# A change to a kernel

A Trainium2 kernel in raw Bass. Each change is traced through the code before it is run; then its result is given, and at the end why.

## The inputs

The reference program's inputs, by name, type and shape:

~~~text
L0_attn_x: float32 [4, 512, 128]
L0_attn_w_qkv: float32 [384, 128]
L0_attn_b_qkv: float32 [384]
L0_attn_w_out: float32 [128, 128]
L0_attn_b_out: float32 [128]
L0_ffn_Wg: float32 [128, 8]
L0_ffn_W1: float32 [8, 128, 256]
L0_ffn_b1: float32 [8, 256]
L0_ffn_W2: float32 [8, 256, 128]
L0_ffn_b2: float32 [8, 128]
L0_c: float32 [4, 128]
L0_wmod: float32 [128, 768]
L1_attn_Wq: float32 [128, 128]
L1_attn_Wk: float32 [128, 128]
L1_attn_Wv: float32 [128, 128]
L1_attn_Wo: float32 [128, 128]
L1_attn_bo: float32 [128]
L1_attn_betas: float32 [1, 4, 1, 1]
L1_attn_mem: float32 [4, 32, 32]
L1_attn_z: float32 [4, 32, 1]
L1_ffn_Wqkv: float32 [6, 128, 3072]
L1_ffn_q_scale: float32 [6, 64]
L1_ffn_k_scale: float32 [6, 64]
L1_ffn_Wo: float32 [6, 1024, 128]
L1_ffn_ln_g: float32 [6, 128]
L1_ffn_ln_b: float32 [6, 128]
L1_ffn_W1: float32 [6, 128, 682]
L1_ffn_b1: float32 [6, 682]
L1_ffn_W2: float32 [6, 341, 128]
L1_ffn_b2: float32 [6, 128]
L1_c: float32 [4, 128]
L1_wmod: float32 [128, 768]
~~~

## The kernel

This version passes the check below. Parts that the changes do not touch are left out, as marked.

~~~python
import math
from contextlib import ExitStack
import numpy as np
import concourse.bass as bass
from concourse import mybir
F32 = mybir.dt.float32
F32R = mybir.dt.float32r
BF16 = mybir.dt.bfloat16
ALU = mybir.AluOpType
ACT = mybir.ActivationFunctionType
AX = mybir.AxisListType
P = 128
# ... lines 13 to 20 left out
DEPTH, HL, DL, WIN = 6, 16, 64, 32
INNER = HL * DL
PAIRS = HL // 2
# ... lines 24 to 27 left out
G = P // GW
# ... lines 29 to 31 left out
def shape_constants():
# ... lines 33 to 39 left out
    i = (p % WIN)[:, None]
    j = np.arange(2 * WIN)[None, :]
    ok = (i <= j) & (j <= i + WIN)
    first = ok & ~((p[:, None] < WIN) & (j < WIN))
    wmask = np.stack([np.where(ok, 0.0, BIG), np.where(first, 0.0, BIG)], 1).astype(f)
    half = np.arange(0, DL, 2, dtype=f)
    inv_freq = f(1.0) / f(10000.0) ** (half / f(DL))
# ... lines 47 to 49 left out
    base = (half + f(0.4 * DL)) / f(1.4 * DL)
    power = (t - S // 2) / f(WIN // 2)
    sc = base[None, :] ** power[:, None]
    sc = np.concatenate([sc, sc], -1)
    sign = np.where(np.arange(DL) < DL // 2, -1.0, 1.0).astype(f)
# ... lines 55 to 57 left out
    rot = rot.reshape(4, T, P, DL).transpose(2, 0, 1, 3).astype(f)
    rev = np.broadcast_to(np.arange(NE, 0, -1, dtype=f), (P, T, NE))
# ... lines 60 to 63 left out
class Chain:
    def __init__(self, eng, sem, base=0):
        self.eng, self.sem, self.base, self.n = eng, sem, base, 0
    def do(self, ins):
        self.mark(ins)
        self.settle()
    def mark(self, ins):
        ins.then_inc(self.sem, 1)
# ... lines 72 to 80 left out
def build(nc, ins, out):
    ctx = ExitStack()
    with ctx:
        def sb(name, shape, dt=F32):
            return ctx.enter_context(nc.sbuf_tensor(name, shape, dt))
        def here():
            return (nc.sbuf_base + 31) // 32 * 32
        def sem(name):
            return ctx.enter_context(nc.semaphore(name))
# ... lines 90 to 94 left out
        wmask = sb("wmask", [P, 2, 2 * WIN])
        rot = sb("rot", [P, 4, T, DL])
# ... lines 97 to 122 left out
        wo = sb("wo", [P, PAIRS, P])
# ... lines 124 to 126 left out
        qks = sb("qks", [P, 2, DEPTH + 1, DL])
        lcol = sb("lcol", [P, DEPTH, 9])
        rtab = sb("rtab", [P, 4, T, DL])
# ... lines 130 to 183 left out
        setup.at = pt_at
# ... lines 185 to 215 left out
        ss = a.take(2, 2 * HL).rearrange("p k (h u) -> p k h u", u=2)
        rr = a.take(2, HL)
        rl = a.take(2, HL)
        rs = a.take(2, HL)
        Vt = a.take(T, INNER)
        qT = a.take(PAIRS, P)
        kT = a.take(PAIRS, WIN + S)
        Tm = a.take(HL, 2 * WIN)
        E0 = a.take(HL, 2 * WIN)
        mx = a.take(HL)
        sm = a.take(HL)
        ri = a.take(HL)
        PT = a.take(PAIRS, P)
# ... lines 229 to 231 left out
        V2 = slab[:, 0:G * INNER].rearrange("p (b w f) -> p b w f", b=2, w=G)
        Ex = (E0, slab[:, G * INNER:(G + 1) * INNER].rearrange("p (h k) -> p h k", k=2 * WIN))
# ... lines 234 to 238 left out
        oo = ctx.enter_context(nc.psum_tensor("oo", [P, 2, S], F32))
# ... lines 240 to 242 left out
        AUX = oo[:, 1]
# ... lines 244 to 247 left out
        ld_q, ld_k, ld_v, ld_wo, ld_ff = sem("ld_q"), sem("ld_k"), sem("ld_v"), sem("ld_wo"), sem("ld_ff")
# ... lines 249 to 280 left out
        qk_tr, qk_cp, sc_mm, t_sub, e_exp, ri_ok = (
            sem("qk_tr"), sem("qk_cp"), sem("sc_mm"), sem("t_sub"), sem("e_exp"), sem("ri_ok"))
        e_tr, en_ok = sem("e_tr"), sem("en_ok")
# ... lines 284 to 299 left out
        NORM_AT = {n_: i for i, n_ in enumerate(NORMS)}
        ENTERED = {n_: i for i, n_ in enumerate(n_ for n_ in NORMS if n_[0] != "A")}
        NORM_BANKS = {n_: (sc[:, 1], oo[:, 1]) for n_ in NORMS}
        for b_ in range(B):
            NORM_BANKS["A", b_] = (None, AUX)
            NORM_BANKS["D", b_] = (oo[:, 0], oo[:, 1])
# ... lines 306 to 308 left out
        NORM_BANKS["C", 3] = (oo[:, 0], oo[:, 1])
        LN_COLS = {"A": (CA, SA), "B": (CB, SB), "C": (6 + CA, 6 + SA), "D": (6 + CB, 6 + SB)}
        FFB = (oo, tr, oo)
        WOB = (sc[:, 0], oo[:, 1])
        LD_W = (ld_q, ld_k, ld_v)
        LNB_BANKS = (oo[:, 0], tr[:, 0])
# ... lines 315 to 319 left out
        NB = DEPTH * B
        NTILE = NB * T
# ... lines 322 to 336 left out
        TX, TA, TZ, MY, MZ = NTILE - 3, NTILE - 2, NTILE - 1, NB - 2, NB - 1
        LAST_FF = {MY: (pj, tr, pj), MZ: (pj, sc, oo)}
# ... lines 339 to 341 left out
        def _(sp):
            def load(dst, src, late=0):
                sp.dma_start(dst, src, allow_slow_non_contiguous=True).then_inc((ld_const, ld_mid, ld_late)[late], 16)
                N_CONST.append(late)
            x_v = ins["L0_attn_x"].rearrange("b (t p) k -> b p t k", p=P)
            def load_x(b):
                sp.dma_start(rows(b), x_v[b]).then_inc(ld_x[b], 16)
            load(ident[:, :], ins["ident"])
            load_x(0)
            for k in range(2):
                load(cT[:, k, :], ins[f"L{k}_c"].rearrange("b k -> k b"))
            for k in range(2):
                load(wmod[:, k, :], ins[f"L{k}_wmod"])
            load(wnat[:, 0:3, :], ins["L0_attn_w_qkv"].rearrange("(a n) k -> n a k", a=3))
            for k, n in enumerate(("L0_attn_w_out", "L1_attn_Wq", "L1_attn_Wk", "L1_attn_Wv", "L1_attn_Wo")):
                load(wnat[:, 3 + k, :], ins[n])
            load(beta[:, 0, :], ins["L1_attn_betas"].rearrange("a h b c -> (a h b c)").partition_broadcast(P))
            sp.wait_ge(zeroed, 1)
            for j in range(2):
                for c in range(3):
                    load(bst[c * GW:(c + 1) * GW, 0, j, :],
                         ins["L0_attn_b_qkv"][j * P:(j + 1) * P].rearrange("(g r) -> r g", g=G), 1)
            load(bv[:, :], ins["L0_attn_b_qkv"][2 * P:3 * P].partition_broadcast(P), 1)
            load(bout[:, 0:1], ins["L0_attn_b_out"].unsqueeze(1), 1)
            load(bout[:, 1:2], ins["L1_attn_bo"].unsqueeze(1), 1)
            load(hm[:, :], ins["hm"], 1)
            load(alibi, ins["alibi"], 1)
            for b in range(1, B):
                load_x(b)
            load(wg[:, :], ins["L0_ffn_Wg"], 2)
            load(mw1, ins["L0_ffn_W1"].rearrange("e k h -> k e h"), 2)
            load(mw2, ins["L0_ffn_W2"].rearrange("e (c k) n -> k e c n", c=2), 2)
            for c in range(2):
                load(mb1[:, :, c], ins["L0_ffn_b1"][:, c * P:(c + 1) * P].rearrange("e k -> k e"), 2)
            load(mb2[:, :], ins["L0_ffn_b2"], 2)
            load(rev[:, :, :], ins["rev"], 2)
            load(causal, ins["causal"], 2)
            sp.wait_ge(zeroed, 3)
            for h in range(H1):
                load(memz[h * D1:(h + 1) * D1, h * D1:(h + 1) * D1], ins["L1_attn_mem"][h], 2)
                load(memz[h * D1:(h + 1) * D1, P + h:P + h + 1], ins["L1_attn_z"][h], 2)
            load(wmask[:, :, :], ins["wmask"], 2)
            load(rot[:, :, :, :], ins["rot"], 2)
            load(qks[:, 0, 0:DEPTH, :], ins["L1_ffn_q_scale"].partition_broadcast(P), 2)
            load(qks[:, 1, 0:DEPTH, :], ins["L1_ffn_k_scale"].partition_broadcast(P), 2)
            for k, n in enumerate(("L1_ffn_ln_g", "L1_ffn_ln_b", "L1_ffn_b2")):
                load(lcol[:, :, k], ins[n].rearrange("l k -> k l"), 2)
            for k, (o, n) in enumerate(CH):
# ... lines 390 to 396 stand in the diff
                             ins["L1_ffn_Wqkv"][l:l + 1, :, k * INNER:(k + 1) * INNER]
# ... lines 398 to 405 stand in the diff
                             ).then_inc(ld_ff, 16)
                for k, (o, n) in enumerate(CH):
                    sp.dma_start(w2[0:n, k, :],
                                 ins["L1_ffn_W2"][l:l + 1, o:o + n, :].rearrange("a k n -> (a k) n")
                                 ).then_inc(ld_ff, 16)
            def windows(g, t):
                sp.wait_ge(v_cp, g * 2 + 2)
                wait(sp, o_mm, g - 1)
                for u in range(2):
                    f = slice(u * S, (u + 1) * S)
                    for w in range(1, G):
                        sp.dma_start(V2[u * DL:(u + 1) * DL, t % 2, w, :],
                                     Vt[(w - 1) * WIN:(w + 1) * WIN, t, f]).then_inc(v2_in[t % 2], 16)
                    sp.dma_start(V2[u * DL + WIN:(u + 1) * DL, t % 2, 0, :], Vt[0:WIN, t, f]
                                 ).then_inc(v2_in[t % 2], 16)
                    if t > 0:
                        sp.dma_start(V2[u * DL:u * DL + WIN, t % 2, 0, :], Vt[P - WIN:P, t - 1, f]
                                     ).then_inc(v2_in[t % 2], 16)
            def slot(s_):
                l, b, t, g = s_.l, s_.b, s_.t, s_.g
# ... lines 426 to 438 left out
            def gate_spread(b):
                sp.wait_ge(s_ev, b + 1)
                sp.dma_start(gate_mem[b], sT[0:NE, :]).then_inc(gate_out, 16)
                if b == 0:
                    sp.wait_ge(pv_done, B * H0 // 4)
                if b >= 2:
                    sp.wait_ge(m_sc, (b - 1) * NE)
                sp.wait_ge(gate_out, b * 16 + 16)
                for n in range(TURNED, NE):
                    sp.dma_start(gate_rows[:, b % 2, n - TURNED, :], gate_mem[b, n].partition_broadcast(P)
# ... lines 449 to 451 left out
            sp.wait_ge(scores, B * H0 * T + 3 * H1 * T)
            for k in range(3):
                sp.dma_start(wqkv[:, k, :], ins["L1_ffn_Wqkv"][0, :, k * INNER:(k + 1) * INNER]
                             ).then_inc(LD_W[k], 16)
            sp.wait_ge(pv_done, B // 2 * 10)
            wo_weights(0)
            ff_weights(0)
            sp.wait_ge(zeroed, 8)
            run_slots(slot)
            windows(TZ, T - 1)
            out_v = out.rearrange("b (t p) k -> b p t k", p=P)
            for b in range(B):
                sp.wait_ge(f_cp, b + 1)
                sp.dma_start(out_v[b], fout[:, b, :].rearrange("p (t k) -> p t k", k=P)).then_inc(st_out, 16)
            sp.wait_ge(st_out, 16 * B)
# ... lines 467 to 472 left out
        def _(pe):
            def mm(o, l, r, start=True, stop=True, **k):
                return nc.tensor.matmul(o, l, r, start=start, stop=stop, **k)
# ... lines 476 to 504 left out
            for k in range(2):
                for j in range(6):
                    last = mm(pj[:, 0, (6 * k + j) * B:(6 * k + j + 1) * B],
# ... lines 508 to 511 left out
            def stack(k, b, i, bank):
                mm(bank, wst[:, k, i % 2, i // 2, :], H(b)).then_inc(st_mm, 1)
            def value_rows(k, b, bank):
                for t in range(T):
                    last = mm(bank[:, t * P:(t + 1) * P], H(b)[:, t * P:(t + 1) * P], wT[:, 4 * k + 2, :])
# ... lines 517 to 525 left out
            def mem_query(b, bank):
                mm(bank, wT[:, 4, :], H(b)).then_inc(qk_mm, 1)
            def memory(b, banks):
                pe.wait_ge(elu_s, b + 1)
                for t in range(T):
                    last = mm(banks[t // 2][:, (t % 2) * (P + H1):(t % 2 + 1) * (P + H1)],
# ... lines 532 to 541 left out
            def out_project(k, b, bank):
                pe.wait_ge(of_ev, k * B + b + 1)
                mm(bank, wT[:, 4 * k + 3, :], OS[b % 2]).then_inc(prj, 1)
            def group_out(k, g):
                gb = places(k)[3]
                pe.wait_ge(o_copied, gb + g + 1)
                for t in range(T):
                    last = tp(oo[:, 0, t * P:(t + 1) * P], OTs[:, t * P:(t + 1) * P])
# ... lines 550 to 560 left out
            def weigh(k, g, i, lo, hi):
                nh = places(k)[0]
                for j in range(lo, hi):
                    for r in range(4):
                        h, q = 4 * g + r, slice(32 * r, 32 * r + 32)
                        last = mm(oo[q, 0, i * P:(i + 1) * P], VH[(h // nh + k) % 2][:, j, h % nh, :],
                                  PTh[:, h % PTR, BLK[i] + j, :], start=(j == 0), stop=(j == i),
                                  skip_group_check=True)
                if j == T - 1:
                    last.then_inc(pv_done, 1)
            def heads(k, h0, h1, each):
                nh, hb, sbs, gb = places(k)
                for h in range(h0, h1 + 2):
# ... lines 574 to 579 left out
                    for i in range(T):
                        if h < h1:
# ... lines 582 to 586 left out
                            mm(SBANK[n % 3][:, 0:(i + 1) * P], q_[:, i * P:(i + 1) * P],
# ... lines 588 to 612 left out
            def first_layer(h):
# ... lines 614 to 616 left out
                if b < B - 1:
# ... lines 618 to 629 left out
                    for f, i in enumerate(FILL.get(r, ())):
# ... lines 631 to 634 left out
                        stack(0, b + 1, i, oo[:, 0] if f else AUX)
                    if r == 12:
                        pe.wait_ge(o_tok, h // 4 - 1)
                        value_rows(0, b + 1, oo[:, 0])
# ... lines 639 to 656 left out
            def logits(b, bank):
                for t in range(T):
                    last = mm(bank[:, t * NE:(t + 1) * NE], H(b)[:, t * P:(t + 1) * P], wg[:, :])
                last.then_inc(lg_mm, 1)
            def up(j):
                b, n = divmod(j, NE)
                for c in range(2):
                    if j >= 1:
                        pe.wait_ge(m_relu, j * 2 - 1 + c)
                    mm(pj[:, c], mw1[:, n, c * P:(c + 1) * P], H(b)).then_inc(m_h, 1)
            def spread(j):
# ... lines 668 to 672 left out
                for t in range(T):
                    w = GATES[b % 2][:, t * NE + n:t * NE + n + 1].broadcast_to([P, P])
                    last = tp(tr[:, j % 2, t * P:(t + 1) * P], w)
                last.then_inc(m_bc, 1)
            def down(j):
                b, n = divmod(j, NE)
                if n == 0:
# ... lines 680 to 684 left out
                    mm(oo[:, 0], mb2[:, :], sT[0:NE, :], stop=False)
                pe.wait_ge(m_sc, j + 1)
                for c in range(2):
                    last = mm(oo[:, 0], mw2[:, n, c, :], hsc[:, j % 2, c, :], start=False,
                              stop=(n == NE - 1 and c == 1))
                last.then_inc(m_y, 1)
            def beside(b, n):
# ... lines 692 to 707 left out
                if b >= 2:
# ... lines 709 to 711 left out
                    if n == 3:
                        memory(b - 2, (sc[:, 1], oo[:, 1]))
# ... lines 714 to 745 left out
            def second_layer():
# ... lines 747 to 769 left out
                out_turn(1, 1, oo[:, 0])
# ... lines 771 to 774 left out
                out_project(1, 1, oo[:, 0])
# ... lines 776 to 799 left out
                for u in range(2):
                    mm(sc[:, u], ident[:, :], YT[:, 0:S])
# ... lines 802 to 824 left out
            def project(g, t, c):
# ... lines 826 to 829 left out
                x_, w_ = slice(t * P, (t + 1) * P), slice(c % 2 * S, (c % 2 + 1) * S)
                k = c // 2
                mm(pj[:, c % 2], xs_hi[:, x_], w_hi[k][:, w_], stop=False)
                mm(pj[:, c % 2], xs_hi[:, x_], w_lo[:, k, w_], start=False, stop=False)
                mm(pj[:, c % 2], xs_lo[:, x_], w_hi[k][:, w_], start=False).then_inc(pj_mm, 1)
            def turn(g, t, j):
                pe.wait_ge(qk_rdy, g * 2 + j // 2 + 1)
                for u in range(4):
                    pr = 4 * (j % 2) + u
                    last = tp(tr[:, j % 2, u * P:(u + 1) * P], ra[:, t % 2, j // 2, pr * P:(pr + 1) * P])
                last.then_inc(qk_tr, 1)
            def turn_probs(g, j):
                pe.wait_ge(en_ok, g + 1)
                for u in range(4):
                    pr = 4 * j + u
                    last = tp(tr[:, j, u * P:(u + 1) * P], Ex[g % 2][:, 2 * pr:2 * pr + 2, :])
                last.then_inc(e_tr, 1)
            def window_scores(g, t, i):
                pe.wait_ge(qk_cp, g * 4 + 3 + i)
                if i == 0:
                    pe.wait_ge(masked, g + 1)
                for pr in range(4 * i, 4 * i + 4):
                    for u in range(2):
                        d = slice(u * DL, (u + 1) * DL)
                        for w in range(G):
                            last = mm(sc[w * WIN:(w + 1) * WIN, u, pr * 2 * WIN:(pr + 1) * 2 * WIN],
                                      qT[d, pr, w * WIN:(w + 1) * WIN],
                                      kT[d, pr, t * P + w * WIN:t * P + (w + 2) * WIN],
                                      start=False, stop=True, skip_group_check=True)
                if i == 1:
                    last.then_inc(sc_mm, 1)
            def values(g, i):
                n, t = divmod(g, T)
                if i == 0:
                    pe.wait_ge(pt_cp, g * 2 + 2)
# ... lines 865 to 878 stand in the diff
                o, w = CH[k]
                mm(bank[0:w, 0], w1[:, DI + o:DI + o + w], hB)
                mm(bank[0:w, 1], w1[:, o:o + w], hB).then_inc(w1_mm, 1)
            def slot(s_):
                l, b, t, n, g = s_.l, s_.b, s_.t, s_.n, s_.g
                m1, m2 = s_.m1, s_.m2
                def turn_q():
                    for j in range(2):
                        if g >= 2:
                            pe.wait_ge(qk_cp, (g - 2) * 4 + 3 + j)
                        if t == 1 and m2 is not None and j == 0:
                            pe.wait_ge(lnb_out, m2 + 1)
                        if t == 2 and m2 is not None:
                            pe.wait_ge(ff_ev, m2 * FFC + 2)
                        turn(g - 1, t - 1, j)
                def turn_k():
                    for j in range(2):
                        if g >= 3:
                            pe.wait_ge(pt_cp, (g - 3) * 2 + j + 1)
                        else:
# ... lines 899 to 915 left out
                def wo_half(m, i):
                    pe.wait_ge(o_cp, (m * T + 2 + 2 * i) * 2)
                    half = slice(i * (S // 2), (i + 1) * (S // 2))
                    for p_ in range(PAIRS):
                        last = mm(WOB[i][:, half], wo[:, p_, :], oT[:, p_, half], start=(p_ == 0),
                                  stop=(p_ == PAIRS - 1))
                    if i == 0:
                        last = mm(sc[:, 0, S // 2:S], w_hi[0][:, 0:P], xs_hi[:, 0:S // 2], start=False,
                                  skip_group_check=True)
                    last.then_inc(wo_mm, 1)
                def ff_down(m):
                    pe.wait_ge(ff_ev, m * FFC + 3)
                    for k, (o, w) in enumerate(CH):
                        last = mm(oo[:, 0], w2[0:w, k, :], fa[0:w, k, :], start=(k == 0), stop=(k == FFC - 1))
                    last.then_inc(w2_mm, 1)
                if b == 0 and t == 0:
                    pe.wait_ge(wl_ok[0], l + 1)
                if t < 2:
                    pe.wait_ge(xs_l, n * 2 + t + 1)
                project(g, t, 0)
                project(g, t, 1)
                if g > 0:
                    crossing(g, 1)
                if t == 1 and m2 is not None:
                    pe.wait_ge(o_cp, (g - 3) * 2)
                    pe.wait_ge(lnb_out, m2 + 1)
                    if b == 2:
                        pe.wait_ge(ld_ff, l * 64 + 64)
                    ff_up(m2, 0, FFB[0])
                if t == 3 and m1 is not None:
                    wo_half(m1, 1)
                if g >= 1:
# ... lines 948 to 954 stand in the diff
                    pe.wait_ge(o_cp, (g - 3) * 2)
                    ff_down(m2)
                if b == 0 and t == 0:
                    pe.wait_ge(wl_ok[1], l + 1)
                project(g, t, 2)
                if g == 0:
                    crossing(g, 1)
                if g >= 3:
                    probs()
                project(g, t, 3)
                crossing(g, 2)
                if g >= 3:
                    banks_free()
                    values(g - 3, 0)
                if g >= 1:
                    turn_k()
                if g >= 3:
                    values(g - 3, 1)
                if t == 0 and m2 is not None:
                    pe.wait_ge(qk_cp, (g - 1) * 4 + 3)
# ... lines 975 to 1001 left out
            def last_out_project(i):
                half = slice(i * (S // 2), (i + 1) * (S // 2))
                for p_ in range(PAIRS):
                    last = mm(WOB[i][:, half], wo[:, p_, :], oT[:, p_, half], start=(p_ == 0),
                              stop=(p_ == PAIRS - 1))
                last.then_inc(wo_mm, 1)
            def last_down(m):
                for k, (o, w) in enumerate(CH):
                    pe.wait_ge(ff_ev, m * FFC + max(k, 1) + 1)
                    last = mm(LAST_DOWN[m], w2[0:w, k, :], fa[0:w, k, :], start=(k == 0), stop=(k == FFC - 1))
                last.then_inc(w2_mm, 1)
            def drain():
                for j in range(2):
                    pe.wait_ge(qk_cp, (TZ - 1) * 4 + 3 + j)
                    turn(TZ, T - 1, j)
                for j in range(2):
                    pe.wait_ge(qk_cp, TZ * 4 + j + 1)
# ... lines 1019 to 1021 left out
                for j in range(2):
                    pe.wait_ge(pt_cp, TX * 2 + j + 1)
                    turn(TZ, T - 1, 2 + j)
                values(TX, 1)
                pe.wait_ge(qk_cp, TZ * 4 + 3)
                norm_back(LNB, LNB_BANKS[1], MY)
                window_scores(TZ, T - 1, 0)
                window_scores(TZ, T - 1, 1)
                pe.wait_ge(lnb_out, MY + 1)
                for j in range(2):
                    turn_probs(TA, j)
                pe.wait_ge(v_cp, TZ * 2 + 2)
                ff_up(MY, 0, LAST_FF[MY][0])
                values(TA, 0)
                values(TA, 1)
                pe.wait_ge(t_sub, TZ + 1)
                pe.wait_ge(o_cp, TA * 2)
                last_out_project(0)
                final(0)
                for j in range(2):
                    pe.wait_ge(pt_cp, TA * 2 + j + 1)
                    turn_probs(TZ, j)
                values(TZ, 0)
                values(TZ, 1)
# ... lines 1046 to 1054 left out
                norm_in(LNB, oo[:, 0], xsF)
# ... lines 1056 to 1066 left out
        def _(ve):
# ... lines 1068 to 1078 left out
            def ln_apply(sems, bank, k):
                ve.wait_ge(sems[2], k + 1)
                for t in range(T):
                    last = v.tensor_scalar(xn[:, t, :], bank[:, t * P:(t + 1) * P], mv[:, t, 0:1],
                                           rstd[:, t:t + 1], ALU.subtract, ALU.mult)
# ... lines 1084 to 1104 left out
            v.tensor_tensor(cw[:, 2], cw[:, 0], cT[:, :, :], ALU.mult).then_inc(silu_d, 1)
            ch.do(v.tensor_scalar(beta[:, 2, :], beta[:, 1, :], 1.0, None, ALU.add))
            ch.do(v.reciprocal(beta[:, 1, :], beta[:, 2, :]))
            ch.do(v.tensor_scalar(beta[:, 2, :], beta[:, 1, :], -1.0, 1.0, ALU.mult, ALU.add))
# ... lines 1109 to 1113 left out
            for k in range(2):
                for j in range(2):
                    for c in range(3):
                        v.tensor_scalar(wst[:, k, j, :, c * GW:(c + 1) * GW],
                                        wT[:, 4 * k + j, :].rearrange("p (g r) -> p g r", r=GW),
                                        1 / math.sqrt(D0) if k == 0 and j == 0 else 1.0, None, ALU.mult)
# ... lines 1120 to 1123 left out
            ch.do(v.tensor_scalar(bst[:, 0, 0, :], bst[:, 0, 0, :], 1 / math.sqrt(D0), None, ALU.mult))
# ... lines 1125 to 1130 left out
            for j in (GA, GB, 6 + GA, 6 + GB):
                ins_ = v.tensor_scalar(gsgn[:, :, j], modT[:, :, j], 0.0, 2.0, ALU.is_ge, ALU.mult)
            ch.do(ins_)
            for j in (GA, GB, 6 + GA, 6 + GB):
                ins_ = v.tensor_scalar(gneg[:, :, j], modT[:, :, j], -1.0, 0.25, ALU.mult, ALU.max)
# ... lines 1136 to 1139 left out
            for j in (GA, GB, 6 + GA, 6 + GB):
                ins_ = v.scalar_tensor_tensor(out=modT[:, :, j], in0=gsgn[:, :, j], scalar=-1.0,
                                              in1=modT[:, :, j], op0=ALU.add, op1=ALU.mult)
            ch.do(ins_)
            ve.sem_inc(mod_ok, 1)
            def low(k, b, i, bank):
                g_, j = i // 2, i % 2
                q = slice((j + 1) * GW, (j + 2) * GW)
# ... lines 1148 to 1173 left out
            def memory(b, banks):
# ... lines 1175 to 1180 left out
                ch.do(v.tensor_tensor(den, den, beta[:, 1, :].unsqueeze(1).broadcast_to([P, T, H1]),
                                      ALU.mult))
                for t in range(T):
                    z = (t % 2) * (P + H1)
                    ins_ = v.tensor_tensor(
                        AM(b)[:, t, :].rearrange("p (h d) -> p h d", d=D1),
                        banks[t // 2][:, z:z + P].rearrange("p (h d) -> p h d", d=D1),
                        den[:, t, :].unsqueeze(2).broadcast_to([P, H1, D1]), ALU.mult)
                ins_.then_inc(am_ok, 1)
            def mix(b):
# ... lines 1191 to 1193 left out
                for t in range(T):
                    ins_ = v.tensor_tensor(o[:, t], o[:, t],
                                           beta[:, 2, :].unsqueeze(2).broadcast_to([P, H1, D1]), ALU.mult)
                ch.do(ins_)
                v.tensor_tensor(o_, o_, AM(b), ALU.add).then_inc(mixed, 1)
            def add_out(k, b, bank):
                ve.wait_ge(prj, k * B + b + 1)
                g_ = 6 * k + GA
                ch.do(v.tensor_scalar(tmp[:, :], bank, bout[:, k:k + 1], modT[:, b, g_:g_ + 1],
                                      ALU.add, ALU.mult))
                v.tensor_tensor(X(b), X(b), tmp[:, :], ALU.add).then_inc(x_add, 1)
            def group_out(k, g):
# ... lines 1206 to 1208 left out
                s_ = slice(4 * g % (2 * H0), 4 * g % (2 * H0) + 4)
                ve.wait_ge(o_tr, gb + g + 1)
                o = OT(k, b).rearrange("p t (h d) -> p t h d", d=d)[:, :, gl:gl + 4, :]
                i_ = oo[:, 0].rearrange("p (t h d) -> p t h d", t=T, d=PADH)
# ... lines 1213 to 1216 left out
                for t in range(T):
                    last = v.tensor_tensor(o[:, t], i_[:, t, :, 0:d], rinv[:, s_, t].unsqueeze(2)
                                           .broadcast_to([P, 4, d]), ALU.mult)
# ... lines 1220 to 1256 left out
            def first_layer(h):
# ... lines 1258 to 1260 left out
                if b < B - 1:
# ... lines 1262 to 1264 left out
                    for f, i in enumerate(FILL.get(r, ())):
                        low(0, b + 1, i, oo[:, 0] if f else AUX)
                    if r == 12:
                        value_rows(0, b + 1, oo[:, 0])
# ... lines 1269 to 1284 left out
            def wide(k):
                return rs4[:, k].unsqueeze(2).broadcast_to([P, T, NE])
# ... lines 1287 to 1291 left out
            def route_sum(b):
# ... lines 1293 to 1295 left out
                ch.do(v.tensor_tensor(R[2], R[1], wide(2), ALU.mult))
            def pick(src, m, eq, key, first, s):
                ch.do(v.tensor_reduce(rs4[:, m], R[src], AX.X, ALU.max))
                ch.do(v.tensor_tensor(R[eq], R[src], wide(m), ALU.is_equal))
                ch.do(v.tensor_tensor(R[key], R[eq], rev[:, :, :], ALU.mult))
                ch.do(v.tensor_reduce(rs4[:, s], R[key], AX.X, ALU.max))
                ch.do(v.tensor_tensor(R[first], rev[:, :, :], wide(s), ALU.is_equal))
            def route_pick(b, n):
                if n == 0:
                    pick(2, 3, 3, 4, 5, 0)
                else:
                    ch.do(v.scalar_tensor_tensor(out=R[6], in0=R[5], scalar=-2.0, in1=R[2], op0=ALU.mult,
                                                 op1=ALU.add))
                    pick(6, 4, 7, 8, 9, 1)
            def route_out(b):
# ... lines 1311 to 1313 left out
                ch.do(v.tensor_tensor(R[10], R[10], R[2], ALU.mult))
                v.tensor_tensor(R[11 + b % 2], R[10], wide(5), ALU.mult).then_inc(routed, 1)
            def add_experts(b):
                ve.wait_ge(m_y, (b + 1) * NE)
                ch.do(v.tensor_scalar(tmp[:, :], oo[:, 0], modT[:, b, GB:GB + 1], None, ALU.mult))
                v.tensor_tensor(X(b), X(b), tmp[:, :], ALU.add).then_inc(x_add, 1)
            def experts():
                for j in range(NE * B):
# ... lines 1322 to 1337 left out
                    v.tensor_tensor(hsc[:, j % 2], hes[:, j % 2], gate.unsqueeze(1).broadcast_to([P, 2, S]),
                                    ALU.mult).then_inc(m_sc, 1)
# ... lines 1340 to 1345 left out
                    if b >= 2:
# ... lines 1347 to 1350 left out
                        if n == 3:
                            memory(b - 2, (sc[:, 1], oo[:, 1]))
# ... lines 1353 to 1369 left out
            def second_layer():
# ... lines 1371 to 1389 left out
                add_out(1, 1, oo[:, 0])
# ... lines 1391 to 1423 left out
            def table_rows(l, dst):
                for k in range(2):
                    qv = qks[:, k, l:l + 1, :]
                    v.tensor_tensor(dst[:, 2 * k], rot[:, 2 * k], qv.broadcast_to([P, T, DL]), ALU.mult)
                    for u in range(2):
                        h_ = slice(u * DL // 2, (u + 1) * DL // 2)
                        o_ = slice((1 - u) * DL // 2, (2 - u) * DL // 2)
                        last = v.tensor_tensor(dst[:, 2 * k + 1, :, h_], rot[:, 2 * k + 1, :, h_],
                                               qks[:, k, l:l + 1, o_].broadcast_to([P, T, DL // 2]),
                                               ALU.mult)
# ... lines 1434 to 1441 left out
            def rotate(g, t, c):
# ... lines 1443 to 1445 left out
                src = pj[:, c % 2].rearrange("p (h u d) -> p h u d", u=2, d=DL // 2)
                tc_ = rtab[:, 2 * k, t, :].rearrange("p (u d) -> p u d", u=2)
                ts_ = rtab[:, 2 * k + 1, t, :].rearrange("p (u d) -> p u d", u=2)
                wide = [P, PAIRS, 2, DL // 2]
                co = slice(hf * S, (hf + 1) * S)
                v.tensor_tensor(ra[:, t % 2, k, co].rearrange("p (h u d) -> p h u d", u=2, d=DL // 2), src,
                                tc_.unsqueeze(1).broadcast_to(wide), ALU.mult)
                v.tensor_tensor(rb[:, k, co].rearrange("p (h u d) -> p h u d", u=2, d=DL // 2),
                                src[:, :, ::-1, :], ts_.unsqueeze(1).broadcast_to(wide), ALU.mult
                                ).then_inc(rot_ev, 1)
            def lengths(g, c):
                k, hf = c // 2, c % 2
                v.tensor_reduce(ss[:, k, hf * PAIRS:(hf + 1) * PAIRS, 0],
                                sq[:, c % 2].rearrange("p (h d) -> p h d", d=DL), AX.X, ALU.add
                                ).then_inc(ss_ok, 1)
            def clamp(g, k):
                ve.wait_ge(ss_ok, g * 4 + 2 * k + 2)
                wait(ve, qk_rdy, g * 2 - 2 + k + 1)
                v.tensor_reduce(rr[:, k, :], ss[:, k, :, :], AX.X, ALU.max).then_inc(r_ok, 1)
            def soft1(g):
                ve.wait_ge(sc_mm, g + 1)
                s_v = sc[:, :, :].rearrange("p u (a b) -> p (u a) b", b=2 * WIN)
                v.tensor_reduce(mx, s_v, AX.X, ALU.max).then_inc(mx_ok, 1)
                ve.wait_ge(mx_ok, g + 1)
                v.tensor_tensor(Tm.rearrange("p (a u) b -> p u a b", u=2),
                                sc[:, :, :].rearrange("p u (a b) -> p u a b", b=2 * WIN),
                                mx.rearrange("p (u a) -> p u a", u=2).unsqueeze(3)
                                .broadcast_to([P, 2, PAIRS, 2 * WIN]), ALU.subtract).then_inc(t_sub, 1)
            def sums(g):
                ve.wait_ge(e_exp, g + 1)
                wait(ve, en_ok, g)
# ... lines 1477 to 1482 stand in the diff
            def tables(l):
                wait(ve, tab_ok, l * 2)
                table_rows(l, rnext).then_inc(tabs, 1)
            def ff_gate(m, k, bank):
                w = CH[k][1]
                ve.wait_ge(gelu_ev, m * FFC + k + 1)
                v.scalar_tensor_tensor(out=fa[0:w, k, :], in0=bank[0:w, 1], scalar=lcol[0:w, m // B, 3 + k:4 + k],
                                       in1=ge[0:w, k, :], op0=ALU.add, op1=ALU.mult).then_inc(ff_ev, 1)
            def add_attention(m, i):
                at = m % B * S + i * (S // 2)
                half = YT[:, at:at + S // 2]
                ve.wait_ge(wo_mm, m * 2 + i + 1)
                v.tensor_tensor(half, WOB[i][:, i * (S // 2):(i + 1) * (S // 2)], half, ALU.add
                                ).then_inc(y_att, 1)
            def add_ff(m, bank):
                y = YT[:, m % B * S:m % B * S + S]
                ve.wait_ge(w2_mm, m + 1)
                v.scalar_tensor_tensor(out=y, in0=bank, scalar=lcol[:, m // B, 2:3], in1=y,
                                       op0=ALU.add, op1=ALU.add).then_inc(y_ff, 1)
            def slot(s_):
# ... lines 1503 to 1516 left out
                if g == 0:
                    crossing(g, 2)
                lengths(g, 1)
                if g > 0:
                    crossing(g, 2)
                if t == 1 and m1 is not None:
                    add_attention(m1, 0)
                if t == 2 and m2 is not None:
                    add_ff(m2, oo[:, 0])
                if t == 3 and m1 is not None:
                    add_attention(m1, 1)
                if g >= 2:
                    sums(g - 2)
                if b == 0 and t == 0:
                    ve.wait_ge(tab_ok, l * 2 + 2)
                wait(ve, qk_tr, (g - 2) * 4 + 4)
                rotate(g, t, 2)
                if g == 0:
                    ve.wait_ge(zeroed, 10)
                clamp(g, 0)
# ... lines 1537 to 1542 stand in the diff
                    tables(l + 1)
                lengths(g, 3)
                clamp(g, 1)
                crossing(g, 4)
                if t == 1 and m2 is not None:
                    ff_gate(m2, 1, FFB[1])
                    ff_gate(m2, 2, FFB[2])
                if t == 3 and m1 is not None:
                    ln_stats(LNB, LNB_BANKS[0], m1, m1)
                if g >= 1:
                    soft1(g - 1)
            ve.sem_inc(y_ff, 1)
            def final_sum(b):
                if b == 0:
                    ve.wait_ge(sum_ok, NTILE * 2)
                ve.wait_ge(y_ff, (DEPTH - 1) * B + b + 2)
                v.scalar_tensor_tensor(out=fin[:, b, :], in0=YT[:, b * S:(b + 1) * S],
                                       scalar=modT[:, b, 6 + GB:7 + GB], in1=XT[:, b * S:(b + 1) * S],
                                       op0=ALU.mult, op1=ALU.add).then_inc(x_fin, 1)
            def final_copy(b):
                ve.wait_ge(f_tr, b + 1)
                v.tensor_copy(fout[:, b, :], LAST_TURN[b]).then_inc(f_cp, 1)
            def drain():
# ... lines 1566 to 1575 stand in the diff
                add_attention(MZ, 1)
                ff_gate(MY, 2, LAST_FF[MY][2])
                final_copy(1)
                add_ff(MY, LAST_DOWN[MY])
                ln_stats(LNB, oo[:, 0], MZ, MZ)
                ln_apply(LNB, oo[:, 0], MZ)
                final_sum(2)
                for k in range(FFC):
                    ff_gate(MZ, k, LAST_FF[MZ][k])
                final_copy(2)
                add_ff(MZ, LAST_DOWN[MZ])
                final_sum(3)
                final_copy(3)
            run_slots(slot)
            drain()
        @block.scalar
        def _(ac):
            def act(o, i, f, **k):
                return nc.scalar.activation(o, i, f, **k)
            def log_exp_tables():
                nc.scalar.add_instruction(mybir.InstLoadActFuncSet(
                    name=nc.get_next_instruction_name(), act_func_set_id=LOG_EXP, ins=[], outs=[]))
# ... lines 1598 to 1626 left out
            def group_out(k, g):
# ... lines 1628 to 1631 left out
                act(OTs, oo[:, 0], ACT.Copy).then_inc(o_copied, 1)
# ... lines 1633 to 1658 left out
            def first_layer(h):
# ... lines 1660 to 1662 left out
                if b < B - 1:
                    if r == 2:
                        norm_end("A", b + 1)
                    for f, i in enumerate(FILL.get(r, ())):
                        high(0, b + 1, i, oo[:, 0] if f else AUX)
# ... lines 1668 to 1702 left out
            def second_layer():
# ... lines 1704 to 1713 left out
                out_copy(1, 1, oo[:, 0])
# ... lines 1715 to 1743 left out
            def shifted(dst, y, lo, hi):
                act(dst[0:hp, lo:hi], y[0:hp, lo:hi], ACT.Copy)
                a_ = max(lo, 1)
                return act(dst[hp:P, a_:hi], y[hp:P, a_ - 1:hi - 1], ACT.Copy)
# ... lines 1748 to 1765 left out
            def copy_v(g, t, c):
                ac.wait_ge(pj_mm, g * 6 + c + 5)
                act(Vt[:, t, :].rearrange("p (u a d) -> p a u d", u=2, d=DL)[:, 4 * c:4 * c + 4],
                    pj[:, c].rearrange("p (a u d) -> p a u d", u=2, d=DL), ACT.Copy).then_inc(v_cp, 1)
# ... lines 1770 to 1774 left out
            def take_qk_part(g, t, j):
                ac.wait_ge(qk_tr, g * 4 + j + 1)
                src = tr[:, j % 2].rearrange("p (a b) -> p a b", b=P)
                pr = slice(4 * (j % 2), 4 * (j % 2) + 4)
                dst = qT[:, pr, :] if j < 2 else kT[:, pr, WIN + t * P:WIN + (t + 1) * P]
                act(dst, src, ACT.Copy).then_inc(qk_cp, 1)
            def mask(g, t):
                wait(ac, t_sub, g)
                act(sc[:, :, :].rearrange("p u (a b) -> p (u a) b", b=2 * WIN),
                    wmask[:, 1 if t == 0 else 0, :].unsqueeze(1).broadcast_to([P, HL, 2 * WIN]), ACT.Copy
                    ).then_inc(masked, 1)
            def take_probs(g, j):
# ... lines 1787 to 1789 left out
                act(PT[:, 4 * j:4 * j + 4, :], tr[:, j].rearrange("p (a b) -> p a b", b=P), ACT.Copy
                    ).then_inc(pt_cp, 1)
            def take_out(g, j):
# ... lines 1793 to 1799 left out
                act(oT[:, 4 * j:4 * j + 4, t * P:(t + 1) * P], oo[:, j].rearrange("p (a b) -> p a b", b=P),
# ... lines 1801 to 1805 left out
            def weigh_scores(g):
                ac.wait_ge(t_sub, g + 1)
                wait(ac, e_tr, (g - 1) * 2)
                act(Ex[g % 2], Tm, ACT.Exp, scale=8.0).then_inc(e_exp, 1)
# ... lines 1810 to 1883 left out
            def drain():
                for j in range(2):
                    take_qk_part(TZ, T - 1, j)
                weigh_scores(TA)
                for j in range(2):
                    take_probs(TX, j)
                mask(TZ, T - 1)
                for j in range(2):
                    take_qk_part(TZ, T - 1, 2 + j)
# ... lines 1893 to 1895 left out
                for j in range(2):
                    take_probs(TA, j)
                weigh_scores(TZ)
                gelu(MY, 0, LAST_FF[MY][0])
                take_out(TA, 0)
                take_out(TA, 1)
                for j in range(2):
                    take_probs(TZ, j)
                gelu(MY, 1, LAST_FF[MY][1])
                take_out(TZ, 0)
                take_out(TZ, 1)
# ... lines 1907 to 1915 left out
        def _(gp):
            p_ = nc.gpsimd
            ch = Chain(gp, pool_c)
            p_.memset(bst[:, :, :, :], 0.0).then_inc(zeroed, 1)
            p_.memset(memz[:, :], 0.0).then_inc(zeroed, 1)
            p_.memset(lcol[:, :, :], 0.0).then_inc(zeroed, 1)
            ch.do(p_.memset(half_neg[:, :], -0.5))
            def power(sems, k):
                gp.wait_ge(sems[7], k + 1)
                p_.tensor_scalar(rstd[:, :], mv[:, :, 1], 1.0, EPS, ALU.mult, ALU.add).then_inc(sems[1], 1)
                gp.wait_ge(sems[1], k + 1)
                p_.tensor_tensor(rstd[:, :], rstd[:, :], half_neg[:, 0:T], ALU.pow).then_inc(sems[2], 1)
            def mask_heads():
                for h in range(B * H0):
# ... lines 1930 to 1935 left out
                    gp.wait_ge(st_lo, made(0, b) + 2 * g_ + 1)
                    if h >= 2:
                        gp.wait_ge(scores, (h - 1) * T)
                    p_.tensor_scalar(Qm[:, h % 2, :], QS[b % 2][:, g_, :], hm[:, hl % (H0 // G):hl % (H0 // G) + 1],
                                     1.0, ALU.mult, ALU.mult).then_inc(q_masked, 1)
            power(LNA, 0)
            gp.wait_ge(ld_mid, n_mid)
            mask_heads()
            for area in (xs_hi[:, 0:1].bitcast(F32), xs_lo[:, 0:1].bitcast(F32), xsF[:, 0:1],
                         qks[:, :, DEPTH, :]):
                p_.memset(area, 0.0).then_inc(zeroed, 1)
            for i in range(NORM_AT["B", B - 1], len(NORMS) - 2):
                power(LNA, i)
            gp.wait_ge(scores, B * (H0 + H1) * T)
            p_.memset(V2, 0.0).then_inc(zeroed, 1)
            def add_parts(g, t, k):
                gp.wait_ge(rot_ev, g * 4 + 2 * k + 2)
                r_ = ra[:, t % 2, k, :]
                p_.tensor_tensor(r_, r_, rb[:, k, :], ALU.add).then_inc(sum_ok, 1)
            def newton(g, k):
                gp.wait_ge(pow_ok, g * 2 + k + 1)
                p_.tensor_tensor(rl[:, k, :], rs[:, k, :], rs[:, k, :], ALU.mult).then_inc(newt, 1)
                gp.wait_ge(newt, g * 8 + 4 * k + 1)
                p_.tensor_tensor(rl[:, k, :], rl[:, k, :], rr[:, k, :], ALU.mult).then_inc(newt, 1)
                gp.wait_ge(newt, g * 8 + 4 * k + 2)
                p_.tensor_scalar(rl[:, k, :], rl[:, k, :], -0.5, 1.5, ALU.mult, ALU.add).then_inc(newt, 1)
                gp.wait_ge(newt, g * 8 + 4 * k + 3)
                p_.tensor_tensor(rs[:, k, :], rs[:, k, :], rl[:, k, :], ALU.mult).then_inc(newt, 1)
            def scaled(g, t, k):
                gp.wait_ge(sum_ok, g * 2 + k + 1)
                gp.wait_ge(newt, g * 8 + 4 * k + 4)
                r3 = ra[:, t % 2, k, :].rearrange("p (h d) -> p h d", d=DL)
                p_.tensor_tensor(r3, r3, rs[:, k, :].unsqueeze(2).broadcast_to([P, HL, DL]), ALU.mult
                                 ).then_inc(qk_rdy, 1)
            def low_half(k, y, lo, hi):
                gp.wait_ge(xs_h, k)
                hp = P // 2
                p_.tensor_tensor(xs_lo[0:hp, lo:hi], y[0:hp, lo:hi], xs_hi[0:hp, lo:hi], ALU.subtract
                                 ).then_inc(xs_m, 1)
                gp.wait_ge(xs_m, k)
                a_ = max(lo, 1)
                p_.tensor_tensor(xs_lo[hp:P, a_:hi], y[hp:P, a_ - 1:hi - 1], xs_hi[hp:P, a_:hi], ALU.subtract
                                 ).then_inc(xs_l, 1)
                gp.wait_ge(xs_l, k)
# ... lines 1980 to 1990 stand in the diff
                if s_.ahead is not None and b == B - 1 and t == T - 1:
# ... lines 1992 to 1999 stand in the diff
                newton(g, 0)
                if t == 0:
                    low_half(n * 2 + 2, YT[:, s_.y0:s_.y0 + S], P, S)
                scaled(g, t, 0)
                if s_.ahead is not None and t == 2:
                    low_half(n * 2 + 3, YT[:, s_.ahead:s_.ahead + S], 0, P)
                newton(g, 1)
                if t == 3 and s_.m1 is not None:
                    power(LNB, s_.m1)
                scaled(g, t, 1)
            weights_low(0, 0)
            gp.wait_ge(wl_ok[0], 1)
            low_half(1, YT[:, 0:S], 0, P)
            gp.wait_ge(pv_done, B // 2 * 10)
# ... lines 2014 to 2021 stand in the diff
        'L1_attn_Wv', 'L1_attn_Wo', 'L1_attn_bo', 'L1_attn_betas', 'L1_attn_mem', 'L1_attn_z',
        'L1_ffn_Wqkv', 'L1_ffn_q_scale', 'L1_ffn_k_scale', 'L1_ffn_Wo', 'L1_ffn_ln_g', 'L1_ffn_ln_b',
        'L1_ffn_W1', 'L1_ffn_b1', 'L1_ffn_W2', 'L1_ffn_b2', 'L1_c', 'L1_wmod']
def kernel(**inputs):
    import concourse.bacc as _bacc
    from concourse.bass_utils import run_bass_kernel_spmd as _run
    nc = _bacc.Bacc("TRN2", target_bir_lowering=False, num_devices=1)
    arrays, aps = {}, {}
    for name, a in [(n, inputs[n]) for n in _INS] + list(shape_constants().items()):
        a = np.ascontiguousarray(a)
        arrays[f"in_{name}"] = a
        aps[name] = nc.dram_tensor(f"in_{name}", a.shape, mybir.dt.from_np(a.dtype), kind="ExternalInput").ap()
    out = nc.dram_tensor("out_x", (B, S, P), F32, kind="ExternalOutput").ap()
    build(nc, aps, out)
    r = _run(nc, [arrays], core_ids=[0])
    return r.results[0]["out_x"]
~~~

## The check

Each version is built for the chip and then run in the instruction-level simulator with its race detector on. The run must end, and the outputs must be finite and agree with the reference within bounds. A version can fail by a data race, a semaphore race, a deadlock, NaN or inf, wrong values, a read of memory that it has not written, or a refusal by the build. The simulator fills memory that was never written with NaN and refuses most reads of bytes that still belong to an earlier tile.

## Change 1, to the kernel above

~~~diff
--- before.py
+++ after.py
@@ -390,7 +390,7 @@
                 for part_ in range(2):
                     load(lcol[0:n, :, 3 + 3 * part_ + k],
                          ins["L1_ffn_b1"][:, part_ * DI + o:part_ * DI + o + n].rearrange("l k -> k l"), 2)
-            w_v = ins["L1_ffn_Wo"].rearrange("l (p k) n -> l k p n", k=P)
+            w_v = ins["L1_ffn_Wo"].rearrange("l (p e u k) n -> l e u k p n", e=2, u=2, k=DL)
             def qkv_weights(l, k):
                 wait(sp, pj_mm, (l * (T * B) - 1) * 6 + 2 + 2 * k)
                 sp.dma_start(wqkv[:, k, :],
@@ -398,8 +398,10 @@
                              .rearrange("a k n -> (a k) n")).then_inc(LD_W[k], 16)
             def wo_weights(l):
                 wait(sp, wo_mm, l * (2 * B))
-                sp.dma_start(wo[:, :, :], w_v[l:l + 1].rearrange("a k p n -> (a k) p n")
-                             ).then_inc(ld_wo, 16)
+                for e in range(2):
+                    for u in range(2):
+                        c = (u + e) % 2
+                        sp.dma_start(wo[c * DL:(c + 1) * DL, e::2, :], w_v[l, e, u]).then_inc(ld_wo, 16)
             def ff_weights(l):
                 wait(sp, w2_mm, l * B)
                 sp.dma_start(w1[:, :], ins["L1_ffn_W1"][l:l + 1].rearrange("a k n -> (a k) n")
@@ -865,14 +867,16 @@
                     pe.wait_ge(v2_in[t % 2], (n * 20 + 10 * (t // 2) + 10) * 16 if t % 2 else
                                (n * 18 + 10 * (t // 2) + 8) * 16)
                     wait(pe, o_cp, g * 2)
-                for a_ in range(4):
+                for a0 in (0, 2):
                     for w in range(G):
                         q = slice(w * WIN, (w + 1) * WIN)
-                        for u in range(2):
-                            d, k = slice(u * DL, (u + 1) * DL), (u + i) % 2
-                            pr = 4 * k + a_
-                            last = mm(oo[d, k, a_ * P + w * WIN:a_ * P + (w + 1) * WIN],
-                                      V2[d, t % 2, w, pr * DL:(pr + 1) * DL], PT[d, pr, q], skip_group_check=True)
+                        for a_ in (a0, a0 + 1):
+                            for u in range(2):
+                                d, c, k = slice(u * DL, (u + 1) * DL), (u + a_) % 2, (u + i) % 2
+                                pr = 4 * k + a_
+                                last = mm(oo[c * DL:(c + 1) * DL, k, a_ * P + w * WIN:a_ * P + (w + 1) * WIN],
+                                          V2[d, t % 2, w, pr * DL:(pr + 1) * DL], PT[d, pr, q],
+                                          skip_group_check=True)
                 if i == 1:
                     last.then_inc(o_mm, 1)
             def ff_up(m, k, bank):
@@ -948,7 +952,7 @@
                     turn_q()
                 if t == 1 and m1 is not None:
                     if b == 1:
-                        pe.wait_ge(ld_wo, l * 16 + 16)
+                        pe.wait_ge(ld_wo, l * 64 + 64)
                     pe.wait_ge(t_sub, g - 1)
                     wo_half(m1, 0)
                 if t == 2 and m2 is not None:
@@ -1477,6 +1481,10 @@
                 v.tensor_reduce(sm, Ex[g % 2], AX.X, ALU.add).then_inc(sm_ok, 1)
                 ve.wait_ge(sm_ok, g + 1)
                 v.reciprocal(ri, sm).then_inc(ri_ok, 1)
+            def normalise(g):
+                ve.wait_ge(ri_ok, g + 1)
+                v.tensor_tensor(Ex[g % 2], Ex[g % 2], ri.unsqueeze(2).broadcast_to([P, HL, 2 * WIN]), ALU.mult
+                                ).then_inc(en_ok, 1)
             def weights_low(l, k):
                 ve.wait_ge(wh_ok[k], l + 1)
                 v.tensor_tensor(w_lo[:, k, :], wqkv[:, k, :], w_hi[k][:, :], ALU.subtract).then_inc(wl_ok[k], 1)
@@ -1537,6 +1545,8 @@
                 if b == 0 and t == 0:
                     weights_low(l, 2)
                 rotate(g, t, 3)
+                if g >= 2:
+                    normalise(g - 2)
                 lengths(g, 2)
                 crossing(g, 3)
                 if b == B - 1 and t == 0 and l < DEPTH - 1:
@@ -1566,10 +1576,12 @@
                 final_sum(0)
                 ln_apply(LNB, LNB_BANKS[0], MY)
                 sums(TA)
+                normalise(TA)
                 final_sum(1)
                 soft1(TZ)
                 final_copy(0)
                 sums(TZ)
+                normalise(TZ)
                 ff_gate(MY, 0, LAST_FF[MY][0])
                 add_attention(MZ, 0)
                 ff_gate(MY, 1, LAST_FF[MY][1])
@@ -1980,11 +1992,6 @@
             def weights_low(l, k):
                 gp.wait_ge(wh_ok[k], l + 1)
                 p_.tensor_tensor(w_lo[:, k, :], wqkv[:, k, :], w_hi[k][:, :], ALU.subtract).then_inc(wl_ok[k], 1)
-            def normalise(g):
-                gp.wait_ge(ri_ok, g + 1)
-                e_ = Ex[g % 2]
-                p_.tensor_tensor(e_, e_, ri.unsqueeze(2).broadcast_to([P, HL, 2 * WIN]), ALU.mult
-                                 ).then_inc(en_ok, 1)
             def slot(s_):
                 l, b, t, n, g = s_.l, s_.b, s_.t, s_.n, s_.g
                 add_parts(g, t, 0)
@@ -1992,8 +1999,6 @@
                     weights_low(l + 1, 0)
                 if g == 1:
                     power(LNA, NORM_AT["D", 3])
-                if g >= 2:
-                    normalise(g - 2)
                 add_parts(g, t, 1)
                 if g == 0:
                     power(LNA, NORM_AT["D", 2])
@@ -2014,8 +2019,6 @@
             p_.memset(kT[:, :, 0:WIN], 0.0).then_inc(zeroed, 1)
             p_.memset(ss[:, :, :, 1], 1e-24).then_inc(zeroed, 1)
             run_slots(slot)
-            normalise(TA)
-            normalise(TZ)
             power(LNB, MZ)
 _INS = ['L0_attn_x', 'L0_attn_w_qkv', 'L0_attn_b_qkv', 'L0_attn_w_out', 'L0_attn_b_out', 'L0_ffn_Wg',
         'L0_ffn_W1', 'L0_ffn_b1', 'L0_ffn_W2', 'L0_ffn_b2', 'L0_c', 'L0_wmod', 'L1_attn_Wq', 'L1_attn_Wk',
~~~

### Trace

1. Hunks in order.
- `w_v`: now `l e u k p n`, a view of `L1_ffn_Wo`.
- `wo_weights`: one DMA becomes four, into `wo[c*DL:(c+1)*DL, e::2, :]`, each adding 16 to `ld_wo`.
- `values`: output partitions move from `d` to `c*DL`; loop order is `a0, w, a_, u`; it touches both `oo` banks.
- PE slot: the `ld_wo` wait goes from `l*16+16` to `l*64+64`.
- Vector: a new `normalise(g)` (`Ex`, `ri`, `ri_ok`, `en_ok`), called in the slot after `rotate(g, t, 3)` and in the drain after `sums(TA)` and `sums(TZ)`.
- Pool: `normalise` is removed from its definition, the slot and the tail.

2. Weight layout. Row r of Wo is ((p*2+e)*2+u)*64+k, and 4*2*2*64 = 1024 = INNER. So pair pr = 2p+e, and head u of the pair is read by `w_v[l, e, u]` with shape [64, 4, 128]. The destination `e::2` over 8 pairs gives 0,2,4,6 or 1,3,5,7, which is [64, 4, 128]. The (e,u) targets are (0,0) to c=0, (0,1) to c=1, (1,0) to c=1, (1,1) to c=0. All 128 partitions by 8 pairs are filled once. The inner run of 128 floats is contiguous. Integer indices on DRAM views (`gate_mem[b, n]`) and stepped slices (`::-1`) already occur in the kernel.

3. Does `values` produce the same permutation? With `pr = 4*k + a_`, the parity of pr is that of `a_`, so c = (u+a_)%2 = (u+e)%2, as in the weights.
- i=0: u=0 writes bank 0, with c = 0,1,0,1 for a_ = 0..3; u=1 writes bank 1, with c = 1,0,1,0.
- i=1: u=0 writes bank 1, with c = 0,1,0,1; u=1 writes bank 0, with c = 1,0,1,0.

Bank 0, a_=1 gets partitions 64-127 from u=0 and 0-63 from u=1. Every bank, block and half is written once, for all four w. `take_out` copies whole partitions into `oT[:, 4*j:4*j+4]`, and `wo_half` and `last_out_project` contract all 128 rows of `wo[:, p_, :]` with `oT[:, p_, half]`. A permutation common to both leaves the sum unchanged.

4. Operands. Both inputs stay at rows `d` (K=64, start 0 or 64) and the output starts at 0 or 64 with M=64. Off-diagonal tiles already occur in `window_scores` (rows `d`, output at `w*WIN`). The output is 32 columns in one bank. `start` is True each time. It clears bits, not data, and no later matmul of this set accumulates on those columns, so no value is lost.

5. Do different row tiles meet in one bank? The Trainium skill's PSUM page says two TensorE writes from different row tiles into one bank × quadrant collide if simultaneous. Inside one i, the bank is (u+i)%2, so row tile 0 has one bank and row tile 1 the other, including the four matmuls a_ = a0, a0+1 with u = 0, 1. That holds.

6. Boundary between i=0 and i=1. In a slot, `values(g - 3, 0)` is followed by `turn_k()`, whose transposes use all 128 rows, then `values(g - 3, 1)`; full-array work stands between. In the drain `values(TA, 0)` and `values(TA, 1)` are adjacent, as are the TZ pair. The last matmul of i=0 is a_=3, u=1: bank 1, c=0, partitions 0-63. The first of i=1 is a_=0, u=0: bank 1, c=0, partitions 0-63. Formerly these were 64-127 and 0-63, so the quadrants differed. This is a genuine new exposure on silicon, at different columns (block 3 against block 0). Both are on one engine queue, which the simulator may well take as ordered, and the bytes are disjoint. The old code already crossed banks between row tiles here. This remains the residual risk; whether the check models it is not shown.

7. `ld_wo` counts. Layer 0: 4*16 = 64, wait 64. Layer 1: 128, wait 128. Layer 5: 384, wait 384. Could layer l's increments meet an older wait? `wait(sp, wo_mm, l * (2 * B))` holds the four DMAs until all 8 `wo_mm` increments of each earlier layer, and the PE has passed the earlier `ld_wo` wait before those. The wait is for the full total, so sharing the semaphore among four is sound. The same `wo_mm` wait covers the write after the reads of `wo`. At b=0, `m1` belongs to layer l-1, so b==1 is still the right place.

8. Vector `normalise`. Slot g=2: `sums(0)` waits `e_exp`>=1, reduces, waits `sm_ok`>=1, then the reciprocal increments `ri_ok` to 1. `normalise(0)` waits `ri_ok`>=1 and writes `Ex[0]`, `en_ok`=1. Slot 3: `sums(1)` has `wait(ve, en_ok, 1)`, so `ri` is not rewritten while being read. A middle trip g=40: `sums(38)` needs `en_ok`>=38, made by `normalise(37)` in slot 39. The product of two fp32 SBUF tensors with the same start partition is legal on VectorE.

9. Against ScalarE and PE on `Ex`: `weigh_scores(g)` waits `e_tr`>=(g-1)*2, so `turn_probs(g-2)` has read that buffer, after `en_ok`>=g-1. `turn_probs(g)` waits `en_ok`>=g+1. Writer and readers stay ordered.

10. Removed waits. Pool loses `ri_ok`>=g-1 in slot g. Its next instruction is `add_parts(g, t, 1)`, waiting `rot_ev`>=4g+4, which Vector raises after `sums(g-2)`, so Pool keeps that knowledge. Conversely, `en_ok` no longer tells Vector or PE that Pool passed `add_parts(·,0)`. Does something lean on it? `clamp` waits `qk_rdy` explicitly; `turn` waits `qk_rdy`; `project` waits `xs_l` and `wl_ok`. For `rb`, `rotate(g,t,0)` runs before `sums(g-2)`, and the `en_ok` seen by then came before `add_parts(g-1,0)`, so it never supplied that order. The opening waits of `rotate` are left out.

11. Cycles. PE slot g needs `normalise(g-3)` through `probs()`; Vector does it in slot g-1, after `rotate(g-1,t,3)`, needing no PE work later than slot g-1. Drain: `normalise(TA)` precedes `soft1(TZ)` and `final_copy(0)`, matching PE's `turn_probs(TA)`, `t_sub`>=TZ+1 and `final(0)`. `sums(TZ)` needs `en_ok`>=TZ, met by `normalise(TA)`. `normalise(TZ)` precedes `ff_gate(MY, 0, …)`. Pool's tail `power(LNB, MZ)` waits on the MZ statistics, after `ln_apply` of MY in Vector order. No cycle appears.

12. Weighing. Data, counts and ordering close. The riskiest new access is the drain's pair of adjacent `values` calls sharing bank 1, partitions 0-63, across row tiles. Inside each call `k = (u + i) % 2` keeps the row tiles apart; across the calls only queue order stands. The forecast is a pass, with a PSUM conflict as the main alternative.

Verdict before the run: it passes the check (chance of passing: 75 in 100).

### Result

The version failed with a data race.

~~~text
PsumBankConflict: PSUM bank conflict (core 0): PE WRITE(oo) and the earlier PE WRITE(oo) both use PSUM bank 7, partitions 0-31, and nothing orders them: the earlier instruction is PE instruction #2776 and engine PE is only synchronized with PE instructions through #2741. PSUM collision: two Tensor Engine matmuls from different row tiles (stationary operands at SBUF partitions 64 and 0, tiling mode 64x64) write the same PSUM bank quadrant (partitions 0-63 and 0-63) without ordering. The PE array runs different row tiles of one tiling mode concurrently; on trn2 this is NRT error 1004 (PSUM_COLLISION) at 4 or more fp32 columns per matmul and silently wrong sums at 1-2 columns.
Prior Instruction I-5575 :  PE Matmult out=[dt.float32@oo_set+992:[[1024, 64], [1, 32]]] in=[dt.float32@arena_set+1780144:[[27504, 64], [1, 32]], dt.float32@slab_set+329664:[[5120, 64], [1, 64]]] start_tensor_calc=True stop_tensor_calc=True tile_size=(64, 64) tile_position=(64, 0) 
Current Instruction I-5588 :  PE Matmult out=[dt.float32@oo_set+512:[[1024, 64], [1, 32]]] in=[dt.float32@arena_set+19408:[[27504, 64], [1, 32]], dt.float32@slab_set+256:[[5120, 64], [1, 64]]] start_tensor_calc=True stop_tensor_calc=True tile_size=(64, 64) tile_position=(0, 0) 
  Fil
~~~

## Trying a fix

Step 6 found this pair: `oo_set+992` is bank 1 of `oo`, a_=3, w=3, u=1, and `oo_set+512` is a_=0, w=0, u=0. I-5575 to I-5588 likely spans `turn_k`, whose transposes the checker does not count as ordering. Binding each bank to one u cures slots and drain alike.

~~~diff
--- before.py
+++ after.py
@@ -401,6 +401,5 @@
                 for e in range(2):
                     for u in range(2):
-                        c = (u + e) % 2
-                        sp.dma_start(wo[c * DL:(c + 1) * DL, e::2, :], w_v[l, e, u]).then_inc(ld_wo, 16)
+                        sp.dma_start(wo[e * DL:(e + 1) * DL, 4 * u:4 * u + 4, :], w_v[l, e, u]).then_inc(ld_wo, 16)
             def ff_weights(l):
                 wait(sp, w2_mm, l * B)
@@ -868,12 +867,12 @@
                                (n * 18 + 10 * (t // 2) + 8) * 16)
                     wait(pe, o_cp, g * 2)
-                for a0 in (0, 2):
+                for a_ in (2 * i, 2 * i + 1):
                     for w in range(G):
                         q = slice(w * WIN, (w + 1) * WIN)
-                        for a_ in (a0, a0 + 1):
+                        for c in range(2):
                             for u in range(2):
-                                d, c, k = slice(u * DL, (u + 1) * DL), (u + a_) % 2, (u + i) % 2
-                                pr = 4 * k + a_
-                                last = mm(oo[c * DL:(c + 1) * DL, k, a_ * P + w * WIN:a_ * P + (w + 1) * WIN],
+                                d = slice(u * DL, (u + 1) * DL)
+                                pr = 2 * a_ + c
+                                last = mm(oo[c * DL:(c + 1) * DL, u, a_ * P + w * WIN:a_ * P + (w + 1) * WIN],
                                           V2[d, t % 2, w, pr * DL:(pr + 1) * DL], PT[d, pr, q],
                                           skip_group_check=True)
~~~

Row tile u now writes only bank u of `oo`, so no order between the two `values` calls is needed. Column block a_, half c holds pair 2*a_+c, head u; `wo[e*DL:(e+1)*DL, 4*u:4*u+4]` holds the same rows. All 32 block writes per call and the 64 counts of `ld_wo` stay. The early stop leaves the later slots and the moved `normalise` untested, so a hidden race is the main risk; a pass is likelier. Chance of passing: 82 in 100.

The patched version passed the check.

The run confirms that binding bank u to row tile u in `values` removes the conflict, with `wo` in matching order; the patched version was not run on a chip. It cures the fault without added waits and gives up no part of the change. No second place to mend shows. "leaves the later slots and the moved `normalise` untested" is partly false: `values(g, 0)` needs `pt_cp`, hence `en_ok` from `normalise(g)`. The reading of `turn_k` and the link from `pt_cp` to `en_ok` through `take_probs` rest partly on left-out lines.

## Why change 1 failed

The rule that decides is in the message and on the Trainium skill's PSUM page: software must order different row tiles of one tiling mode that write one bank × quadrant. The old kernel wrote `oo[d, k, ...]`, so each row tile kept its own partition half even when the banks swapped. A chip is exposed too: in the failing version `values(TA, 0)` and `values(TA, 1)` are back to back at 32 columns.

The trace in hindsight. Step 6 named the exact collision and then discounted it: "Both are on one engine queue, which the simulator may well take as ordered, and the bytes are disjoint". Neither excuse holds: the array runs different row tiles of one tiling mode concurrently, as the message says, and the rule goes by bank × quadrant, not by bytes. Bank 0 had the mirror case, which the step did not list: a_=3, u=0 against a_=0, u=1, both on partitions 64-127.

Step 6 also closed the slot case with "full-array work stands between". The ids leave 12 between, which fits `turn_k` (8 transposes, 4 waits), and even t (slab offsets below 2048) excludes TX. So the reported pair is likely that slot case, and the checker did not count the transposes as ordering. The waits on `qk_rdy` and `pt_cp` there prove nothing about the matmuls just issued.

Step 12 then forecast a pass while "only queue order stands". The remark that the old code "already crossed banks between row tiles" was true but is no excuse: step 6 had just noted that the quadrants differed then. The patched version needs no order there, since the bank no longer depends on i.

To carry over. When a change moves the output banks or partitions of row-tiled matmuls, list row tile, bank and quadrant for all matmuls that no wait orders, across calls too; the mirror case on bank 0 is not the last matmul of one call against the first of the next. Queue order and disjoint columns do not separate two row tiles of one tiling mode in one bank × quadrant.
